# Order of the block-product scaling and the final combine in the Vector engine's steady-state slot

A Trainium2 kernel in raw Bass, reviewed for correctness before it was run.

## The reference

~~~python
import numpy as np
import jax
import jax.numpy as jnp
def _softmax(x, axis=-1):
    return jax.nn.softmax(x, axis=axis)
def _gelu(x):
    return jax.nn.gelu(x, approximate=True)
def _silu(x):
    return jax.nn.silu(x)
def _sigmoid(x):
    return jax.nn.sigmoid(x)
def _layernorm(x, axis=-1, eps=1e-05):
    m = jnp.mean(x, axis=axis, keepdims=True)
    v = jnp.var(x, axis=axis, keepdims=True)
    return (x - m) / jnp.sqrt(v + eps)
def _scatter_add(tgt, idx, src, axis=0):
    return tgt.at[idx].add(src)
def _segment_sum(src, seg, n):
    return jax.ops.segment_sum(src, seg, n)
kernel_name = 'mk_xattn_ffn_d1_seqx_r4_ac5f2b'
def setup_inputs(seed: int=0):
    np.random.seed(seed)
    _w = jnp.asarray
    def _rec_inputs():
        import jax
        import jax.numpy as jnp
        _rk = jax.random.key(seed)
        x = -0.0002928 + 1 * jax.random.normal(jax.random.fold_in(_rk, 1), (128, 128, 256), jnp.float32)
        _lenS = 128 - jax.random.randint(jax.random.fold_in(_rk, 7), (128,), 0, max(1, 128 // 4) + 1, jnp.int32)
        _lenS2 = 128 - jax.random.randint(jax.random.fold_in(_rk, 8), (128,), 0, max(1, 128 // 4) + 1, jnp.int32)
        _ctx_1024P = jax.random.normal(jax.random.fold_in(_rk, 11), (128, 16, 256), jnp.float32)
        _ctx_1024c = jax.random.dirichlet(jax.random.fold_in(_rk, 511), 0.3 * jnp.ones((16,), jnp.float32), (128, 128))
        _ctx_1024t = jnp.einsum('bsk,bkd->bsd', _ctx_1024c, _ctx_1024P)
        _ctx_1024t = _ctx_1024t * jax.lax.rsqrt(jnp.mean(jnp.square(_ctx_1024t)) + 1e-12) * 0.953939
        ctx_1024 = -1.39393e-06 + 0.999914 * (_ctx_1024t + 0.3 * jax.random.normal(jax.random.fold_in(_rk, 611), (128, 128, 256), jnp.float32))
        return (x, ctx_1024)
    x, ctx_1024 = _rec_inputs()
    def _L0_xattn_setup():
        import jax, jax.numpy as jnp
        import numpy as np
        import math
        B, T, E, H = (2, 512, 256, 16)
        D = E // H
        key = jax.random.key(seed)
        ks = jax.random.split(key, 8)
        s = 1.0 / math.sqrt(E)
        return {'input': jax.random.normal(ks[0], (B, T, E), jnp.float32), 'encoded_features': jax.random.normal(ks[1], (B, T, E), jnp.float32), 'Wq': jax.random.normal(ks[2], (E, E), jnp.float32) * s, 'bq': jnp.zeros((E,), jnp.float32), 'Wkv': jax.random.normal(ks[3], (E, 2 * E), jnp.float32) * s, 'bkv': jnp.zeros((2 * E,), jnp.float32), 'Wo': jax.random.normal(ks[4], (E, E), jnp.float32) * s, 'bo': jnp.zeros((E,), jnp.float32)}
    _L0_xattn_all = _L0_xattn_setup()
    _L0_xattn_in = {k: v for k, v in _L0_xattn_all.items() if k in ('Wq', 'bq', 'Wkv', 'bkv', 'Wo', 'bo')}
    del _L0_xattn_all
    def _L0_ffn_setup():
        import jax, jax.numpy as jnp
        import numpy as np
        CAPACITY_RATIO = 0.75
        key = jax.random.key(seed)
        k1, k2, k3 = jax.random.split(key, 3)
        B, L, D = (4, 2048, 256)
        x = jax.random.normal(k1, (B, L, D), dtype=jnp.float32)
        w_router = jax.random.normal(k2, (D,), dtype=jnp.float32) * 0.02
        w_block = jax.random.normal(k3, (D, D), dtype=jnp.float32) * 0.02
        return {'x': x, 'w_router': w_router, 'w_block': w_block}
    _L0_ffn_all = _L0_ffn_setup()
    _L0_ffn_in = {k: v for k, v in _L0_ffn_all.items() if k in ('w_router', 'w_block')}
    del _L0_ffn_all
    return {'x': x, 'ctx_1024': ctx_1024, 'L0_xattn_Wq': _L0_xattn_in['Wq'], 'L0_xattn_bq': _L0_xattn_in['bq'], 'L0_xattn_Wkv': _L0_xattn_in['Wkv'], 'L0_xattn_bkv': _L0_xattn_in['bkv'], 'L0_xattn_Wo': _L0_xattn_in['Wo'], 'L0_xattn_bo': _L0_xattn_in['bo'], 'L0_ffn_w_router': _L0_ffn_in['w_router'], 'L0_ffn_w_block': _L0_ffn_in['w_block']}
def reference(x, ctx_1024, L0_xattn_Wq, L0_xattn_bq, L0_xattn_Wkv, L0_xattn_bkv, L0_xattn_Wo, L0_xattn_bo, L0_ffn_w_router, L0_ffn_w_block):
    import jax
    import jax.numpy as jnp
    def _L0_xattn_ref(input, encoded_features, Wq, bq, Wkv, bkv, Wo, bo):
        import jax, jax.numpy as jnp
        import numpy as np
        import math
        B, T, E, H = (2, 512, 256, 16)
        D = E // H
        b, tq, _ = input.shape
        tk = encoded_features.shape[1]
        q = (input @ Wq + bq).reshape(b, tq, H, D).transpose(0, 2, 1, 3)
        kv = (encoded_features @ Wkv + bkv).reshape(b, tk, 2, H, D).transpose(2, 0, 3, 1, 4)
        k, v = (kv[0], kv[1])
        scores = jnp.einsum('bhqd,bhkd->bhqk', q, k) / math.sqrt(D)
        attn = jax.nn.softmax(scores, axis=2)
        out = jnp.einsum('bhqk,bhkd->bhqd', attn, v)
        out = out.transpose(0, 2, 1, 3).reshape(b, tq, H * D)
        return out @ Wo + bo
    def _L0_ffn_ref(x, w_router, w_block):
        import jax, jax.numpy as jnp
        import numpy as np
        CAPACITY_RATIO = 0.75
        B, L, D = x.shape
        k = max(1, int(L * CAPACITY_RATIO))
        scores = jnp.einsum('bld,d->bl', x, w_router)
        _, top_idx = jax.lax.top_k(scores, k)
        selected = jnp.take_along_axis(x, top_idx[:, :, None], axis=1)
        processed = jax.nn.gelu(jnp.einsum('bkd,de->bke', selected, w_block))
        batch_idx = jnp.arange(B)[:, None]
        out = x.at[batch_idx, top_idx].set(processed)
        return out
    x = x + _L0_xattn_ref(_layernorm(x, axis=-1), ctx_1024, L0_xattn_Wq, L0_xattn_bq, L0_xattn_Wkv, L0_xattn_bkv, L0_xattn_Wo, L0_xattn_bo)
    x = x + _L0_ffn_ref(_layernorm(x, axis=-1), L0_ffn_w_router, L0_ffn_w_block)
    return x
_drawn_inputs = setup_inputs
def setup_inputs(seed=0):
    import zlib
    import numpy as np
    out = dict(_drawn_inputs(seed))
    spreads = {'L0_xattn_bq': (0.0, 0.1), 'L0_xattn_bkv': (0.0, 0.1), 'L0_xattn_bo': (0.0, 0.1)}
    factors = {}
    for name, (base, spread) in spreads.items():
        noise = np.random.default_rng([zlib.crc32(name.encode()), seed]).standard_normal(out[name].shape)
        drawn = base * np.exp(spread * noise) if base else spread * noise
        out[name] = jnp.asarray(drawn.astype(out[name].dtype))
    for name, factor in factors.items():
        out[name] = (out[name] * factor).astype(out[name].dtype)
    return out
~~~

## The kernel before

This version passed the check below.

Parts that the change does not touch are left out, as marked.

~~~python
import math
from contextlib import ExitStack
import concourse.bass as bass
from concourse import mybir
def cross_attention_routed_ffn(
    nc: bass.Bass,
    x: bass.AP,
    ctx_in: bass.AP,
    w_q: bass.AP,
    b_q: bass.AP,
    w_kv: bass.AP,
    b_kv: bass.AP,
    w_o: bass.AP,
    b_o: bass.AP,
    w_router: bass.AP,
    w_block: bass.AP,
    out: bass.AP,
):
    f32 = mybir.dt.float32
    f32r = mybir.dt.float32r
    ALU = mybir.AluOpType
    ACT = mybir.ActivationFunctionType
    AX = mybir.AxisListType
    B, T, E = x.shape
    H = 16
    D = E // H
    P = 128
    C = E // P
    J = 4
    KEEP = int(T * 0.75)
    DROP = T - KEEP
    EPS = 1e-5
    LOWEST = -3.4028234663852886e38
    SCALE = 1.0 / D ** 0.5
    assert T == P and E == C * P and B % 16 == 0 and DROP % 8 == 0
    GROUP = 8
    R = 16
    CUBIC = 0.044715
    SLOPE = (2.0 / math.pi) ** 0.5
    ZW = E + 2
    TINY = 2.0 ** -126
    ctx = ExitStack()
    with ctx:
        def sb(name, shape, dt=f32):
            return ctx.enter_context(nc.sbuf_tensor(name, shape, dt))
        def sem(name):
            return ctx.enter_context(nc.semaphore(name))
# ... lines 48 to 115 left out
        ps_s = ctx.enter_context(nc.psum_tensor("ps_s", [P, J + 1, C, 2, T], f32))
        ps_t = ctx.enter_context(nc.psum_tensor("ps_t", [P, 512], f32))
        ps_a = ctx.enter_context(nc.psum_tensor("ps_a", [P, 512], f32))
        ps_q = ctx.enter_context(nc.psum_tensor("ps_q", [P, 512], f32))
# ... lines 120 to 128 left out
        RANKED = B - R
        RANKS_OF_SLOT = {B - 5: (B - 16, B - 15), B - 4: (B - 14, B - 13), B - 3: (B - 12, B - 11, B - 10),
# ... lines 131 to 229 left out
        U_ON_ACT = tuple(range(B - 9, B))
        SQUARE_ON_ACT, GELU_ON_DVE, PRODUCT_ON_ACT = B - 5, B - 6, B - 4
# ... lines 232 to 290 left out
        def _(pe):
# ... lines 292 to 520 left out
            for s in range(2, B - 1):
                sure = 20 <= s < B - 8
                if s >= 4:
                    transpose_inputs(s + 5, True)
# ... lines 525 to 527 left out
                values(s - 1)
                queries_or_keys(s + 2, 1, sure)
                queries_or_keys(s + 3, 0, sure)
                keep_columns(s - 16)
                candidates(s - 12)
                rank_columns_of_slot(s)
                projection(s - 2, sure)
                pair_ready(s + 1, sure)
                inputs_ready(s + 6)
                block_product(s - 4, sure)
                if sure:
                    scaled_values_ready(s - 1)
                transpose_x1(s - 3, sure)
                router_bank_free(s + 1)
                attention(s - 1, sure)
            scores(B - 1)
            values(B - 2)
# ... lines 545 to 566 left out
        def _(act):
# ... lines 568 to 618 left out
            def unprocessed(b):
# ... lines 620 to 622 left out
                nc.scalar.activation(x1_sb[:, r, :], x1_sb[:, r, :], ACT.Identity, bias=last_beta[:, n:n + 1],
                                     scale=last_alpha[:, n:n + 1]).then_inc(u_act_ready, 1)
            def product_scaled(b):
                act.wait_ge(z_mm, upto(b))
                act.wait_ge(rstd2_ready, upto(b))
# ... lines 628 to 668 left out
            for s in range(2, B):
                sure = 20 <= s < B - 1
                x1_high(s - 4, sure)
                exps(s - 1, 0, halves=(0,))
                attention_copy(s - 2, sure)
                exps(s - 1, 0, halves=(1,))
                gelu_tanh(s - 7)
                inputs_high(s + 5, sure)
                exps(s, 3, sure)
                exps(s, 2)
                exps(s, 1)
# ... lines 680 to 687 left out
            gelu_tanh(B - 6)
            product_scaled(B - 4)
            attention_copy(B - 1)
            gelu_square(B - 4)
# ... lines 692 to 695 left out
            unprocessed(B - 6)
            product_scaled(B - 3)
            x1_high(B - 2)
            x1_high(B - 1)
            gelu_square(B - 3)
            gelu_tanh(B - 4)
            product_scaled(B - 2)
            gelu_square(B - 2)
            unprocessed(B - 5)
            product_scaled(B - 1)
            gelu_square(B - 1)
            gelu_tanh(B - 3)
# ... lines 708 to 714 left out
        def _(dve):
# ... lines 716 to 777 left out
                    dve.wait_ge(exp_ready[2], upto(b))
                    nc.vector.reciprocal(recip[:, b % 4, :].rearrange("p (c j q) -> p j c q", c=C, j=J)[:, 2:4, :, :],
                                         ps_s[:, 2:4, :, :, 0]).then_inc(recip_23_ready, 1)
            def inverse_sums_01(b):
                if has(b):
                    dve.wait_ge(exp_ready[0], upto(b))
                    nc.vector.reciprocal(recip[:, b % 4, :].rearrange("p (c j q) -> p c j q", c=C, j=J)[:, :, 0:2, :],
                                         sums[:, b % 4, :, :, :]).then_inc(recip_ready, 1)
            def inputs_low(b):
                if has(b):
                    n, h = (b // 2) % 4, b % 2
                    dve.wait_ge(t_hi_ready, upto(b))
                    part = (slice(None), n, slice(None), slice(None), slice(h * T, (h + 1) * T))
                    nc.vector.tensor_tensor(t_lo[part].rearrange("p k c t -> p (k c) t"),
                                            inputs_bank(b)[:, :].rearrange("p (n t) -> p n t", t=T),
                                            t_hi[part].rearrange("p k c t -> p (k c) t").bitcast(f32),
                                            ALU.subtract).then_inc(t_lo_ready, 1)
            def queries(b, settled=False):
                if b % 2 == 0 and has(b):
                    dve.wait_ge(q_mm, upto(b + 1))
                    if has(b - 6) and not settled:
                        dve.wait_ge(q_eo_in[(b // 2) % 2], stripes(b - 4))
                    if b == 2:
                        dve.wait_ge(bq_scaled, 1)
                    nc.vector.tensor_tensor(q_raw[:, (b // 2) % 2, :, :, :].rearrange("p c b t -> p c (b t)"),
                                            ps_q[:, :].rearrange("p (c t) -> p c t", c=C),
                                            bq_sb[:, :].rearrange("p (c a) -> p c a", a=1).to_broadcast([P, C, 2 * T]),
                                            ALU.add).then_inc(q_raw_ready, 2)
            def keys(b, settled=False):
                if b % 2 == 0 and has(b):
                    dve.wait_ge(k_mm, upto(b + 1))
                    if has(b - 4) and not settled:
                        dve.wait_ge(s_mm[J - 1], upto(b - 3))
                    if b == 0:
                        dve.wait_ge(qk_bias_in, 32)
                    nc.vector.tensor_tensor(k_sb[:, (b // 2) % 2, :, :],
                                            keys_bank(b)[:, :].rearrange("p (c t) -> p c t", c=C),
                                            bk_sb[:, :].rearrange("p (c a) -> p c a", a=1).to_broadcast([P, C, 2 * T]),
                                            ALU.add).then_inc(k_ready, 2)
            def values_and_bias(b, settled=False):
                if has(b):
                    dve.wait_ge(v_mm, upto(b))
                    if b == 0:
                        dve.wait_ge(vo_bias_in, 32)
                    if has(b - 2) and not settled:
                        dve.wait_ge(v_pad_ready, upto(b - 2))
                    nc.vector.tensor_tensor(v_sb[:, b % 2, :], ps_v, bv_sb[:, :], ALU.add).then_inc(v_ready, 1)
            def product_scaled(b, settled=False):
                if has(b):
                    dve.wait_ge(z_mm, upto(b))
                    if not settled:
                        dve.wait_ge(rstd2_ready, upto(b))
                    if b % 2 == 0 and has(b - R):
                        dve.wait_ge(stored[pair(b)], landed(b - R))
                    if b == 0:
                        dve.wait_ge(w_lo_ready["v"], 1)
                    nc.vector.tensor_scalar(z_sb[:, b % R, :], ps_z, rstd2[:, b % R:b % R + 1], None,
                                            ALU.mult).then_inc(z_ready, 1)
            def gelu_product(b):
                dve.wait_ge(tanh_ready, upto(b))
                nc.vector.scalar_tensor_tensor(z_sb[:, b % R, 0:E], g_sb[:, b % 4, :], 1.0, z_sb[:, b % R, 0:E],
                                               ALU.add, ALU.mult).then_inc(gelu_dve_ready, 1)
            def router(b, step):
                if b % GROUP or not has(b) or b >= RANKED:
                    return
                if step == 0:
                    dve.wait_ge(score_mm, upto(b + 7))
                    nc.vector.tensor_scalar(cand[:, :], ps_cand[:, ::-1], -1.0, None, ALU.mult).then_inc(cand_ready, 8)
                elif step <= 8:
                    rnd, replace = divmod(step - 1, 2)
                    if replace:
                        dve.wait_ge(top_found, b + 2 * rnd + 2)
                        nc.vector.match_replace(cand[:, :], top8[:, :], cand[:, :], LOWEST).then_inc(top_dropped, 2)
                    else:
                        if rnd == 0:
                            dve.wait_ge(cand_ready, b + 8)
                        else:
                            dve.wait_ge(top_dropped, b + 2 * rnd)
                        nc.vector.max(top8[:, :], cand[:, :]).then_inc(top_found, 2)
                elif step == 9:
                    dve.wait_ge(top_dropped, b + 8)
                    if has(b - 1):
                        dve.wait_ge(keep_mm, b)
                    nc.vector.tensor_scalar(keep_row[0:GROUP, ::-1], cand[:, :], LOWEST, None, ALU.is_gt).then_inc(keep_row_ready, 8)
                elif step == 10:
                    dve.wait_ge(keep_mm, b + 8)
                    dve.wait_ge(rstd2_ready, b + 8)
                    g, r = (b // GROUP) % 2, b % R
                    nc.vector.scalar_tensor_tensor(drop_rstd[:, g, :], ps_keep[:, 0:GROUP], -1.0, rstd2[:, r:r + GROUP], ALU.add, ALU.mult)
                    nc.vector.tensor_scalar(half_keep[:, g, :], ps_keep[:, 0:GROUP], 0.5, None, ALU.mult).then_inc(keep_col_ready, 8)
            def final(b, settled=False):
                if has(b):
                    if b in U_ON_ACT:
                        dve.wait_ge(u_act_ready, u_on_act(b))
                    else:
                        dve.wait_ge(u_ready, b + 1 - u_on_act(b))
                    if settled:
                        pass
                    elif b < GELU_ON_DVE:
                        dve.wait_ge(gelu_ready, upto(b))
                    else:
                        dve.wait_ge(gelu_dve_ready, b - GELU_ON_DVE + 1)
                    k, r, n = b % GROUP, b % R, b - RANKED
                    factor = half_keep[:, (b // GROUP) % 2, k:k + 1] if n < 0 else last_half_keep[:, n:n + 1]
                    nc.vector.scalar_tensor_tensor(z_sb[:, r, 0:E], z_sb[:, r, 0:E], factor,
                                                   x1_sb[:, r, :], ALU.mult, ALU.add).then_inc(final_ready, 1)
            def rank(b, through=None):
                n, r = b - RANKED, b % R
                dve.wait_ge(rank_mm, through or n + 1)
                if b == RANKED:
                    dve.wait_ge(index_after_ready, 1)
                if n >= 4:
                    dve.wait_ge(rank_ready, n - 3)
                nc.vector.scalar_tensor_tensor(is_lower[:, n % 4, :], rank_tile(b), z_sb[:, r, E:E + 1], index_after[:, :],
                                               ALU.subtract, ALU.is_lt, accum_out=lower[:, n:n + 1]).then_inc(rank_ready, 1)
            def ranks_of_slot(s):
                for b in RANKS_OF_SLOT.get(s, ()):
                    rank(b, ranked_through(s))
            def last_kept(b, count=1):
                n, r = b - RANKED, b % R
                dve.wait_ge(rank_ready, n + count)
                nc.vector.tensor_scalar(last_half_keep[:, n:n + count], lower[:, n:n + count], DROP - 0.5, 0.5,
                                        ALU.is_ge, ALU.mult)
                nc.vector.scalar_tensor_tensor(last_drop_rstd[:, n:n + count], lower[:, n:n + count], DROP - 0.5,
                                               rstd2[:, r:r + count], ALU.is_lt, ALU.mult).then_inc(last_drop_ready, count)
            def last_scale_and_shift(b, count=1):
                n, r = b - RANKED, b % R
                dve.wait_ge(last_drop_ready, n + count)
                nc.vector.scalar_tensor_tensor(last_beta[:, n:n + count], last_drop_rstd[:, n:n + count], -1.0,
                                               mean2[:, r:r + count], ALU.mult, ALU.mult)
                nc.vector.tensor_scalar(last_alpha[:, n:n + count], last_drop_rstd[:, n:n + count], 1.0, None,
                                        ALU.add).then_inc(last_beta_ready, count)
            def kept_of_slot(s):
                if s in RANKS_OF_SLOT:
                    last_kept(RANKS_OF_SLOT[s][0], len(RANKS_OF_SLOT[s]))
            def scale_and_shift_of_slot(s):
                if s in RANKS_OF_SLOT:
                    last_scale_and_shift(RANKS_OF_SLOT[s][0], len(RANKS_OF_SLOT[s]))
            even_odd_mask()
            stats1_of_pair(0)
            weights_low("q")
            stats1_of_pair(2)
            weights_low("k")
            inputs_low(0)
            inputs_low(1)
            query_bias()
            stats1_of_pair(4)
            inputs_low(2)
            nc.vector.memset(v_pad[:, :, :, :, :], 0.0).then_inc(v_pad_zero, 1)
            keys(0)
            inputs_low(3)
            for j in (3, 2, 1, 0):
                maxima(0, j)
            queries(2)
            weights_low("v")
            inputs_low(4)
            inverse_sums_23(0)
            keys(2)
            stats1_of_pair(6)
            maxima(1, 3)
            maxima(1, 2)
            centre_block_weights()
            inverse_sums_01(0)
            maxima(1, 1)
            inputs_low(5)
            values_and_bias(0)
            maxima(1, 0)
            inputs_low(6)
            inverse_sums_23(1)
            stats1_of_pair(8)
            queries(4)
            for s in range(2, B - 1):
                sure = 20 <= s < B - 1
                x1_low(s - 4)
                if s == 3:
                    block_weights_low()
                router(s - 13, 2)
                router(s - 14, 4)
                router(s - 15, 6)
                router(s - 16, 8)
                maxima(s, 3)
                maxima(s, 2)
                router(s - 16, 9)
                values_and_bias(s - 1, sure)
                inputs_low(s + 5)
                inverse_sums_01(s - 1)
                maxima(s, 1)
                queries(s + 3, sure)
                router(s - 16, 10)
                router(s - 12, 0)
                keys(s + 2, sure)
                residual(s - 2, sure)
                maxima(s, 0)
                ranks_of_slot(s)
                router(s - 12, 1)
                router(s - 13, 3)
                router(s - 14, 5)
                router(s - 15, 7)
                inverse_sums_23(s)
                kept_of_slot(s)
                for b in finals_of_slot(s):
                    final(b, sure and s <= B - 6)
                product_scaled(s - 4, sure)
                stats2_of_pair(s - 3)
                scale_and_shift_of_slot(s)
                if s >= 4:
                    stats1_of_pair(s + 10)
                if s < 4:
                    stats1_of_pair(2 * s + 6)
            x1_low(B - 5)
            maxima(B - 1, 3)
            maxima(B - 1, 2)
            values_and_bias(B - 2)
            inverse_sums_01(B - 2)
            maxima(B - 1, 1)
            residual(B - 3)
            maxima(B - 1, 0)
            ranks_of_slot(B - 1)
            values_and_bias(B - 1)
            inverse_sums_23(B - 1)
            x1_low(B - 4)
            product_scaled(B - 5)
            kept_of_slot(B - 1)
            inverse_sums_01(B - 1)
            scale_and_shift_of_slot(B - 1)
            stats2_of_pair(B - 4)
            x1_low(B - 3)
            for b in range(B - 13, B - 9):
                final(b)
            gelu_product(B - 6)
            rank(B - 5)
            residual(B - 2)
            last_kept(B - 5)
            stats2_of_one(B - 2)
            last_scale_and_shift(B - 5)
            aggregate2_of_one(B - 2)
            final(B - 9)
            residual(B - 1)
            stats2_of_one(B - 1)
            final(B - 8)
            aggregate2_of_one(B - 1)
            rank(B - 4)
            x1_low(B - 2)
            last_kept(B - 4)
            x1_low(B - 1)
            last_scale_and_shift(B - 4)
            final(B - 7)
            gelu_product(B - 5)
            final(B - 6)
            rank(B - 3)
            gelu_product(B - 4)
            last_kept(B - 3)
            final(B - 5)
            last_scale_and_shift(B - 3)
            rank(B - 2)
            gelu_product(B - 3)
            last_kept(B - 2)
            final(B - 4)
            last_scale_and_shift(B - 2)
            rank(B - 1)
            gelu_product(B - 2)
            last_kept(B - 1)
            final(B - 3)
            last_scale_and_shift(B - 1)
            final(B - 2)
            gelu_product(B - 1)
            final(B - 1)
        @block.gpsimd
        def _(pool):
            nc.gpsimd.memset(ident[:, :], 0.0).then_inc(mask_step, 1)
            nc.gpsimd.memset(keep_row[:, :], 0.0).then_inc(mask_step, 1)
            nc.gpsimd.memset(minus_half[:, :], -0.5).then_inc(mask_step, 1)
            nc.gpsimd.memset(w_z_sb[:, :, E + 1:E + 2], 0.0).then_inc(mask_step, 1)
            nc.gpsimd.memset(minus_mean[:, :], -1.0 / E).then_inc(mask_step, 1)
            pool.wait_ge(mask_step, 5)
            nc.gpsimd.affine_select(out=ident[:, :], in_=ident[:, :], compare_op=ALU.not_equal, fill=1.0, base=0,
                                    pattern=[[-1, P]], channel_multiplier=1).then_inc(const_ready, 1)
            nc.gpsimd.memset(q_eo[:, 1, :, :, :, :], 0.0).then_inc(q_eo_zero, 1)
            def mark_later_tokens():
                nc.gpsimd.memset(index_after[:, :], 0.0).then_inc(index_step, 1)
                pool.wait_ge(index_step, 1)
                nc.gpsimd.affine_select(out=index_after[:, :], in_=index_after[:, :], compare_op=ALU.is_ge, fill=TINY, base=0,
                                        pattern=[[-1, P]], channel_multiplier=1).then_inc(index_after_ready, 1)
            def rstd1_of_pair(b):
                if b % 2 == 0 and has(b):
                    r = slice(b % R, b % R + 2)
                    pool.wait_ge(st1_ready, upto(b + 1))
                    nc.gpsimd.tensor_scalar(ve1[:, r], m2_1[:, r], 1.0 / E, EPS, ALU.mult, ALU.add).then_inc(ve1_ready, 2)
                    nc.gpsimd.tensor_scalar(neg_m1[:, r], mean1[:, r], -1.0, None, ALU.mult)
                    pool.wait_ge(ve1_ready, upto(b + 1))
                    nc.gpsimd.tensor_tensor(rstd1[:, r], ve1[:, r], minus_half[:, :], ALU.pow).then_inc(rstd1_ready, 2)
            def normalise(b, settled=False):
                if has(b):
                    r = b % R
                    pool.wait_ge(rstd1_ready, upto(b))
                    if has(b - 4) and not settled:
                        pool.wait_ge(t_mm, upto(b - 4))
                    nc.gpsimd.tensor_scalar(xhat[:, b % 4, :], x_sb[:, r, :], neg_m1[:, r:r + 1], rstd1[:, r:r + 1],
                                            ALU.add, ALU.mult).then_inc(xhat_ready, 1)
            def input_and_bias(b):
                if has(b):
                    pool.wait_ge(xhat_ready, upto(b))
                    if b == 0:
                        pool.wait_ge(vo_bias_in, 32)
                    nc.gpsimd.tensor_tensor(x_sb[:, b % R, :], x_sb[:, b % R, :], bo_sb[:, :],
                                            ALU.add).then_inc(xb_ready, 1)
            def values_over_sums(b, settled=False):
                if has(b):
                    pool.wait_ge(recip_ready, upto(b))
                    if not settled:
                        pool.wait_ge(v_ready, upto(b))
                    if has(b - 2) and not settled:
                        pool.wait_ge(a_mm, upto(b - 2))
                    nc.gpsimd.tensor_tensor(v_pad[:, b % 2, :, 0:3:2, :],
                                            v_sb[:, b % 2, :].rearrange("p (g q d) -> p g q d", q=2, d=D),
                                            recip[:, b % 4, :].rearrange("p (g q a) -> p g q a", q=2, a=1)
                                            .to_broadcast([P, H // 2, 2, D]),
                                            ALU.mult).then_inc(v_pad_ready, 1)
            def rstd2_of_pair(b):
                if b % 2 == 0 and has(b):
                    r = slice(b % R, b % R + 2)
                    pool.wait_ge(st2_ready, upto(b + 1))
                    nc.gpsimd.tensor_scalar(ve2[:, r], m2_2[:, r], 1.0 / E, EPS, ALU.mult, ALU.add).then_inc(ve2_ready, 2)
                    pool.wait_ge(ve2_ready, upto(b + 1))
                    nc.gpsimd.tensor_tensor(rstd2[:, r], ve2[:, r], minus_half[:, :], ALU.pow).then_inc(rstd2_ready, 2)
            def rstd2_of_one(b):
                pool.wait_ge(mean_var_one_ready, b - (B - 2) + 1)
                nc.gpsimd.tensor_scalar(ve2[:, b % R:b % R + 1], m2_2[:, b % R:b % R + 1], 1.0, EPS,
                                        ALU.mult, ALU.add).then_inc(ve2_ready, 1)
                pool.wait_ge(ve2_ready, upto(b))
                nc.gpsimd.tensor_tensor(rstd2[:, b % R:b % R + 1], ve2[:, b % R:b % R + 1], minus_half[:, 0:1],
                                        ALU.pow).then_inc(rstd2_ready, 1)
            def gelu_square(b, settled=False):
                if has(b):
                    pool.wait_ge(z_ready, upto(b))
                    if has(b - 4) and not settled:
                        pool.wait_ge(gelu_ready, upto(b - 4))
                    nc.gpsimd.tensor_tensor(g_sb[:, b % 4, :], z_sb[:, b % R, 0:E], z_sb[:, b % R, 0:E],
                                            ALU.mult).then_inc(square_ready, 1)
            def gelu_factor(b):
                if has(b):
                    if b < SQUARE_ON_ACT:
                        pool.wait_ge(square_ready, upto(b))
                    else:
                        pool.wait_ge(square_act_ready, b - SQUARE_ON_ACT + 1)
                    nc.gpsimd.tensor_scalar(g_sb[:, b % 4, :], g_sb[:, b % 4, :], CUBIC, 1.0,
                                            ALU.mult, ALU.add).then_inc(factor_ready, 1)
            def gelu_cubic(b):
                if has(b):
                    pool.wait_ge(factor_ready, upto(b))
                    nc.gpsimd.tensor_tensor(g_sb[:, b % 4, :], g_sb[:, b % 4, :], z_sb[:, b % R, 0:E],
                                            ALU.mult).then_inc(cubic_ready, 1)
            def gelu_sum(b):
                if has(b):
                    pool.wait_ge(tanh_ready, upto(b))
                    nc.gpsimd.tensor_scalar(g_sb[:, b % 4, :], g_sb[:, b % 4, :], 1.0, 1.0,
                                            ALU.add, ALU.mult).then_inc(gelu_sum_ready, 1)
            def gelu_product(b):
                if has(b):
                    pool.wait_ge(gelu_sum_ready, upto(b))
                    nc.gpsimd.tensor_tensor(z_sb[:, b % R, 0:E], g_sb[:, b % 4, :], z_sb[:, b % R, 0:E],
                                            ALU.mult).then_inc(gelu_ready, 1)
            def scale_and_shift(b):
                if b % GROUP == 0 and has(b) and b < RANKED:
                    g, r = (b // GROUP) % 2, b % R
                    pool.wait_ge(keep_col_ready, upto(b + 7))
                    nc.gpsimd.tensor_tensor(beta[:, g, :], drop_rstd[:, g, :], mean2[:, r:r + GROUP], ALU.mult)
                    nc.gpsimd.tensor_scalar(alpha[:, g, :], drop_rstd[:, g, :], -1.0, 1.0, ALU.mult, ALU.add).then_inc(beta_ready, 8)
            def unprocessed(b, settled=False):
                if has(b):
                    g, k, r, n = (b // GROUP) % 2, b % GROUP, b % R, b - RANKED
                    if n < 0:
                        pool.wait_ge(beta_ready, upto(b))
                        scale, shift = alpha[:, g, k:k + 1], beta[:, g, k:k + 1]
                    else:
                        pool.wait_ge(last_beta_ready, n + 1)
                        scale, shift = last_alpha[:, n:n + 1], last_beta[:, n:n + 1]
                    if not settled:
                        pool.wait_ge(xt_mm, upto(b))
                    nc.gpsimd.tensor_scalar(x1_sb[:, r, :], x1_sb[:, r, :], scale, shift,
                                            ALU.mult, ALU.add).then_inc(u_ready, 1)
            rstd1_of_pair(0)
            normalise(0)
            normalise(1)
            rstd1_of_pair(2)
            normalise(2)
            normalise(3)
            rstd1_of_pair(4)
            normalise(4)
            normalise(5)
            input_and_bias(0)
            input_and_bias(1)
            rstd1_of_pair(6)
            normalise(6)
            normalise(7)
            input_and_bias(2)
            input_and_bias(3)
            pool.wait_ge(v_pad_zero, 1)
            values_over_sums(0)
            rstd1_of_pair(8)
            for s in range(2, 4):
                values_over_sums(s - 1)
                normalise(s + 6)
# ... lines 1181 to 1184 left out
            for s in range(4, B):
                sure = 20 <= s < B - 1
                normalise(s + 7, sure)
                rstd1_of_pair(s + 9)
                rstd2_of_pair(s - 4)
                gelu_square(s - 5, sure)
                values_over_sums(s - 1, sure)
                scale_and_shift(s - 16)
                if s == B - 20:
                    mark_later_tokens()
                for b in finals_of_slot(s):
                    unprocessed(b, sure and s <= B - 6)
                gelu_factor(s - 5)
                gelu_sum(s - 7)
# ... lines 1199 to 1219 left out
_INS = ["x", "ctx_1024", "L0_xattn_Wq", "L0_xattn_bq", "L0_xattn_Wkv", "L0_xattn_bkv", "L0_xattn_Wo", "L0_xattn_bo",
        "L0_ffn_w_router", "L0_ffn_w_block"]
def kernel(**inputs):
# ... lines 1223 to 1228 left out
    for name in _INS:
        a = _np.ascontiguousarray(inputs[name])
        arrays[f"in_{name}"] = a
        args.append(nc.dram_tensor(f"in_{name}", a.shape, _mybir.dt.from_np(a.dtype), kind="ExternalInput").ap())
    shape = inputs["x"].shape
    args.append(nc.dram_tensor("out", shape, _mybir.dt.float32, kind="ExternalOutput").ap())
# ... lines 1235 to 1238 left out
~~~

## The change

In each slot of the main loop, the Vector engine now evacuates the block product (`product_scaled(s - 4, sure)`) before it runs the final combines of older batches. The scaled product feeds the GELU chain and the router, and it frees the `ps_z` bank for the next matmul. Issuing it earlier should shorten those chains, because the final combines wait on GpSimd and only feed output stores. No arithmetic, buffer or semaphore count changes.

~~~diff
--- before.py
+++ after.py
@@ -974,11 +974,11 @@
                 router(s - 14, 5)
                 router(s - 15, 7)
                 inverse_sums_23(s)
                 kept_of_slot(s)
+                product_scaled(s - 4, sure)
                 for b in finals_of_slot(s):
                     final(b, sure and s <= B - 6)
-                product_scaled(s - 4, sure)
                 stats2_of_pair(s - 3)
                 scale_and_shift_of_slot(s)
                 if s >= 4:
                     stats1_of_pair(s + 10)
~~~

## The check

The check is the build for the chip, then a run in the instruction-level simulator with its race detector on. The run must end, and the outputs must be finite and agree with the reference within bounds. The ways it can end:

A. it passes
B. a data race: two accesses to the same memory (SBUF, PSUM or DRAM) that nothing orders, a PSUM bank conflict among them
C. a semaphore race: a wait that different increments can meet, or an increment or clear that is not ordered with a wait and can change what the wait sees
D. deadlock or hang: instructions wait on each other for ever, whether the build finds the cycle, the simulator stops, or the run times out
E. NaN or inf turns up in an output or on the way
F. wrong values: finite, but they differ from the reference by more than the check allows
G. a read of memory that was never written or still holds another tile's data, or an access out of bounds
H. the build refuses the kernel: no space, an operand or instruction that the hardware rules do not allow, or a check of the builder such as low-precision accumulation
I. the chip stops the program with an error

## The review, before the run

The diff moves one call on one in-order engine. The risk lies in what the moved instruction got from the waits that used to stand before it.

**Least trusted: `rstd2` read by `product_scaled` (GpSimd to Vector).**
- The reader is `rstd2[:, b % R:b % R + 1]`. Its wait is conditional: `if not settled: dve.wait_ge(rstd2_ready, upto(b))`. The call passes `sure`, true for 20 <= s < B - 1, so only `z_mm` and, for even b, `stored` are waited on.
- The writer is GpSimd's `rstd2_of_pair(s - 4)`. It acts on even s and writes the pair (s-4, s-3). It waits for `st2_ready`, which `stats2_of_pair(s - 4)` raises at the end of Vector slot s-1. The write is therefore fresh work of GpSimd slot s.
- Before the change, `final` waited on `u_ready`. `unprocessed(b, ...)` raises it later in the same GpSimd slot, after `rstd2_of_pair(s - 4)`. That wait covered the missing `rstd2_ready` wait, and it now comes after the read.

**Other paths that might order this pair, for even s.**
- `z_mm`: PE issues `block_product(s - 4)` before `scaled_values_ready(s - 1)`. The newest GpSimd result behind it through attention is `v_pad_ready` for s-2, from GpSimd slot s-1.
- Input path: `inputs_ready(s + 6)` needs at most `normalise(s + 6)`, from slot s-1. Even `normalise(s + 7)` stands before the `rstd2` write.
- ScalarE path: `inverse_sums_23(s)` waits for `exps(s, 2)`, which follows `gelu_tanh(s - 7)`. The cubic for s-7 must precede `gelu_sum(s - 7)` on GpSimd. The visible body of slot s has none before it, so it comes from slot s-1 or earlier.
- `router(s - 16, 10)` waits for `rstd2_ready` only up to s-8, and only every eighth slot.
- `stored[...]` concerns batches s-20 and s-19 and says nothing about the new pair.

Odd s is safe. Its pair was computed in GpSimd slot s-1, before `values_over_sums(s - 2)`, and PE's attention order carries that into `z_mm`.

The first exposed trip is s = 20, b = 16. The Vector engine reads `rstd2[:, 0:1]` while GpSimd's `pow` writes `rstd2[:, 0:2]` for batches 16 and 17, with nothing between them. In time the read could also return batch 0's value, which is finite. The race detector should object first. Slots before 20 still carry the explicit wait.

**Checked and found less risky.**
- `ps_z`: the `z_mm` wait remains, and reading earlier only frees the bank sooner.
- `z_sb` slot reuse: b and b-16 share a slot. The `stored[pair(b)]` wait on even b remains and covers the pair.
- Deadlock: the store awaited is for s-20 and s-19. A group's mask arrives at slot b+16 for its first batch, so finals should precede slot s by several slots. `finals_of_slot` is not shown, so a small doubt stays.
- `final` and `product_scaled` in one slot touch different batches and different `z_sb` slots. The settled `final` relies on its own `u_ready` wait, which is unchanged.
- Semaphore totals: `z_ready`, `final_ready` and all thresholds keep their counts and per-semaphore order.
- `stats2_of_pair` and `scale_and_shift_of_slot` still follow both calls.
- Shapes, dtypes, PSUM banks and engine legality are untouched.
- NaN is unlikely: every `rstd2` slot was written 16 batches earlier, so a stale value is finite.

The hidden lines might hold another GpSimd-to-Vector wait early in the slot, for instance in `residual` or `maxima`. Their visible roles give no reason for one tied to GpSimd slot s.

Chances: A 7%, B 84%, C 2%, D 3%, E 0.5%, F 2.5%, G 0.5%, H 0.3%, I 0.2%.

Forecast: B.

## The result

The version failed with a data race.

~~~text
RaceCondition: Single-core race (core 0)
READ(rstd2) without proper synchronization with prior op WRITE(rstd2) which is Pool instruction #223, but this READ is only synchronized with Pool instructions through #215.
Prior Instruction I-18538 :  PL TensorTensor out=[dt.float32@rstd2_set:[[16, 128], [1, 2]]] in=[dt.float32@ve2_set:[[16, 128], [1, 2]], dt.float32@minus_half_set:[[2, 128], [1, 2]]] op=AluOpType.pow  update:S[rstd2_r]+=2
Current Instruction I-14496 : DVE TensorScalarPtr wait:S[stored0]>=16 out=[dt.float32@z_sb_set:[[4128, 128], [1, 258]]] in=[dt.float32@ps_t_set:[[512, 128], [1, 258]], dt.float32@rstd2_set:[[16, 128], [1, 1]]] op0=AluOpType.mult reverse0=False op1=AluOpType.bypass reverse1=False apply_transpose=False is_tensor_scalar_addr=False is_scalar_tensor_tensor=False is_tensor_tensor_scan=False negate_second_output=False  update:S[z_ready]++1
~~~

## The repair

A later version passed the same check. Against the failing version:

~~~diff
--- before.py
+++ after.py
@@ -969,19 +969,19 @@
                 residual(s - 2, sure)
                 maxima(s, 0)
                 ranks_of_slot(s)
                 router(s - 12, 1)
                 router(s - 13, 3)
                 router(s - 14, 5)
                 router(s - 15, 7)
                 inverse_sums_23(s)
                 kept_of_slot(s)
-                product_scaled(s - 4, sure)
+                product_scaled(s - 4)
                 for b in finals_of_slot(s):
                     final(b, sure and s <= B - 6)
                 stats2_of_pair(s - 3)
                 scale_and_shift_of_slot(s)
                 if s >= 4:
                     stats1_of_pair(s + 10)
                 if s < 4:
                     stats1_of_pair(2 * s + 6)
             x1_low(B - 5)
~~~

## Why

**The fault.** The call `product_scaled(s - 4, sure)` skips a wait when `sure` is true, and the change moved it above the instruction that supplied the missing ordering. Inside the function, `if not settled: dve.wait_ge(rstd2_ready, upto(b))` guards the read of `rstd2[:, b % R:b % R + 1]`. On the Vector engine `sure` is `20 <= s < B - 1`.

**The trip.** The failing read carries `wait:S[stored0]>=16`. That wait is issued only for even b with `has(b - R)`, so b is at least 16. The first such trip is s = 20, b = 16, which is also the first trip on which `sure` is true. A threshold of 16 fits one store having landed, that of the first pair. `pair` and `landed` are in omitted lines, so this last match is a reading. The read covers one element per partition, column 16 % 16 = 0.

**The writer.** In its own slot 20, GpSimd runs `normalise(s + 7, sure)`, then `rstd1_of_pair(s + 9)`, which does nothing for the odd batch 29, then `rstd2_of_pair(s - 4)`. That last call writes `rstd2[:, 0:2]` with `ALU.pow` for batches 16 and 17. It is the tool's prior instruction: a Pool TensorTensor, op pow, two columns, `update:S[rstd2_r]+=2`.

**What used to order them.** `unprocessed(b, ...)` stands after `rstd2_of_pair(s - 4)` in the same GpSimd slot and raises `u_ready`. `final` waits on `u_ready`. With `final` first, Vector had seen GpSimd past the `pow` before it read `rstd2`. With `product_scaled` first, that wait comes too late.

**What was left.** The tool says the read is synchronised with Pool only through #215, while the write is #223. One ordering that remains runs through `z_mm`: PE's `block_product(s - 4)` follows the attention of the previous PE slot, which needed `v_pad_ready` for s - 2, from GpSimd slot s - 1. The eight-instruction gap also reaches back into GpSimd slot s - 1. The printed lines do not let #215 be named with certainty, because part of the GpSimd slot is left out.

**Odd trips.** These are not exposed by the same path. At odd s, batch s - 4 belongs to the pair written in GpSimd slot s - 1, before `values_over_sums` of that slot, and PE's order carries it into `z_mm`.

**The repair.** One line changes: `product_scaled(s - 4, sure)` becomes `product_scaled(s - 4)`. `settled` is then False, so Vector waits on `rstd2_ready` on every trip where `has(b)` holds. The `pow` adds 2 per pair, so after the pair 14 and 15 the count is 16. Taking `upto(16)` as 17, which the other counts suggest, the wait cannot pass until the pair 16 and 17 has been written.

This is a cure: it adds a real semaphore wait on the producer. The new order is kept; `product_scaled` still precedes the `final` loop. No other line changed, and the version passed.

**Not settled.** The runs do not show how many later even trips would also have raced, since the message names one race. Nor do they show whether the stale value would have been read in time, or whether the earlier issue gains anything. `finals_of_slot` is not printed. That a `final` with a `u_ready` wait ran at s = 20 is inferred from the earlier version passing.

## On a chip

It could do harm on a chip: the architecture page of the Trainium skill says the engines run in parallel and unsynchronised access to the same memory is a real hazard. If Vector got there before GpSimd's `pow`, batch 16 would be scaled with the value batch 0 left in column 0, finite but wrong. Whether the timing would ever allow that is not shown.

## The review in hindsight

The review was right, in letter, buffer, trip and instruction. The deciding step was to ask what the `u_ready` wait in `final` had been giving to the settled `product_scaled`: "That wait covered the missing `rstd2_ready` wait, and it now comes after the read."

It then closed the other visible routes one by one and put the remaining order at GpSimd slot s - 1. The tool's gap between #215 and #223 agrees with that. It also named s = 20, b = 16, and the tool's `stored0` wait fits that trip. No real flaw shows.

## What to carry to other kernels

When a call is moved on an engine that skips waits by a flag such as `settled`, find for each skipped wait which earlier instruction on that engine carries the order, and check that it still stands before the access the skipped wait guarded. A wait for one buffer can silently cover another when both producers are compute instructions in sequence on the same engine; DMAs issued from one engine do not complete in that order. If the covering wait has moved behind the reader, restore the direct wait on the producer's semaphore, as the repair did here.
